# A change to a kernel

A Trainium2 kernel in Tile for eight cores. Each change is traced through the code before it is run; then its result is given, and at the end why.

## The inputs

From the reference program:

~~~python
kernel_name = 'mk_hybrid_d1_jaxref_r4_33d7ad'
~~~

The reference program's inputs, by name, type and shape, before any split over the cores:

~~~text
L0_attn_a_x: bfloat16 [8, 1024, 256]
L0_attn_a_wq: bfloat16 [256, 256]
L0_attn_a_bq: bfloat16 [256]
L0_attn_a_wk: bfloat16 [256, 256]
L0_attn_a_bk: bfloat16 [256]
L0_attn_a_wv: bfloat16 [256, 256]
L0_attn_a_bv: bfloat16 [256]
L0_attn_a_wo: bfloat16 [256, 256]
L0_attn_a_bo: bfloat16 [256]
L0_attn_a_w3d: bfloat16 [3, 256]
L0_attn_a_b3d: bfloat16 [3]
L0_attn_b_Wkqv: bfloat16 [16, 256, 48]
L0_attn_b_bkqv: bfloat16 [16, 48]
L0_ffn_W_r: bfloat16 [256, 256]
L0_ffn_W_k: bfloat16 [256, 256]
L0_ffn_W_v: bfloat16 [256, 256]
L0_ffn_mu_r: bfloat16 [256]
L0_ffn_mu_k: bfloat16 [256]
~~~

## The kernel

This version passes the check below.

~~~python
import concourse.bass as bass
import concourse.tile as tile
from concourse import mybir
F = mybir.ActivationFunctionType
A = mybir.AluOpType
AX = mybir.AxisListType
f32 = mybir.dt.float32
bf = mybir.dt.bfloat16
GROUPS = [list(range(8))]
EPS = 1e-5
LIMIT = 60.0
def input_shard_spec():
    return {"L0_attn_a_x": (("core_a", "core_b", "hbm"), None, None)}
class K:
    def __init__(self, tc, ins, outs):
        self.tc, self.nc, self.ins, self.outs = tc, tc.nc, ins, outs
    def dep(self, later, earlier, why="order"):
        self.tc.add_manual_dep(
            later.ins, earlier.ins.name,
            mybir.DependencyInfo(mybir.DependencyClass.NoSync, mybir.DependencyReason.DATA),
            reason=why)
    def cp(self, eng, out, in_):
        return self.nc.scalar.copy(out, in_) if eng == "a" else self.nc.vector.tensor_copy(out, in_)
    def load(self):
        nc, c, ins = self.nc, self.c, self.ins
        nc.scalar.preload_act_table_set("sqrt_and_others")
        x = ins["L0_attn_a_x"].rearrange("o (t p) d -> p (o t) d", p=128)
        self.x1 = c.tile([128, 8, 256], bf, name="x1")
        for b in range(4):
            nc.sync.dma_start(out=self.x1[:, 2 * b:2 * b + 2, :], in_=x[:, 2 * b:2 * b + 2, :])
        self.w3 = c.tile([3, 256], bf, name="w3")
        nc.gpsimd.dma_start(out=self.w3[:], in_=ins["L0_attn_a_w3d"][:, :])
        self.nat, self.cols = {}, {}
        def nat(n, key, eng):
            t = c.tile([128, 2, 256], bf, name="nat_" + n)
            eng.dma_start(out=t[:], in_=ins[key].rearrange("(c p) d -> p c d", p=128))
            self.nat[n] = t
        def col(n, key, eng):
            t = c.tile([128, 2], bf, name="col_" + n)
            eng.dma_start(out=t[:], in_=ins[key].rearrange("(c p) -> p c", p=128))
            self.cols[n] = t
        nat("wo", "L0_attn_a_wo", nc.scalar)
        nat("wv", "L0_attn_a_wv", nc.scalar)
        nat("wk", "L0_ffn_W_k", nc.scalar)
        nat("wr", "L0_ffn_W_r", nc.sync)
        nat("wz", "L0_ffn_W_v", nc.sync)
        col("muk", "L0_ffn_mu_k", nc.sync)
        col("mur", "L0_ffn_mu_r", nc.sync)
        col("bv", "L0_attn_a_bv", nc.sync)
        self.bo = c.tile([1, 256], bf, name="bo")
        nc.sync.dma_start(out=self.bo[:], in_=ins["L0_attn_a_bo"].rearrange("(o d) -> o d", o=1))
        self.wq_nat = c.tile([128, 2, 16, 48], bf, name="wq_nat")
        wsrc = ins["L0_attn_b_Wkqv"].rearrange("h (c p) f -> p c h f", p=128)
        for cc in range(2):
            nc.sync.dma_start(out=self.wq_nat[:, cc], in_=wsrc[:, cc])
        self.bk = c.tile([1, 16, 48], bf, name="bk")
        nc.sync.dma_start(out=self.bk[:], in_=ins["L0_attn_b_bkqv"].rearrange("(o h) f -> o h f", o=1))
    def consts(self):
        nc, c = self.nc, self.c
        self.ones = c.tile([128, 512], bf, name="ones")
        nc.vector.memset(self.ones[:], 1.0)
        idt = c.tile([128, 128], bf, name="idt")
        nc.vector.memset(idt[:], 1.0)
        nc.gpsimd.affine_select(idt[:], idt[:], pattern=[[1, 128]], compare_op=A.is_equal, fill=0.0,
                                base=0, channel_multiplier=-1)
        self.idt = idt
        self.mhalf = c.tile([128, 8], f32, name="mhalf")
        nc.vector.memset(self.mhalf[:], -0.5)
        self.negm = c.tile([128, 128], bf, name="negm")
        nc.vector.memset(self.negm[:], -1.0 / 256)
        self.RQ = c.tile([128, 8, 18], bf, name="RQ")
        self.RK = c.tile([128, 8, 18], bf, name="RK")
        nc.vector.memset(self.RQ[:], 1.0)
        nc.vector.memset(self.RK[:], 1.0)
        self.Vp = c.tile([128, 8, 257], bf, name="Vp")
        nc.vector.memset(self.Vp[:, :, 256:257], 1.0)
        self.rs1 = c.tile([128, 8], f32, name="rs1")
    def consts_late(self):
        nc, c = self.nc, self.c
        self.e0 = c.tile([128, 128], bf, name="e0")
        nc.gpsimd.memset(self.e0[:], 0.0)
        nc.gpsimd.memset(self.e0[0:1, :], 1.0)
        self.xnT = []
        for l in range(2):
            t = c.tile([128, 2, 1026], bf, name=f"xnT_f{l}")
            nc.gpsimd.memset(t[:, :, 0:2], 0.0)
            self.xnT.append(t)
        self.V = c.tile([128, 8, 16, 17], bf, name="V")
        nc.gpsimd.memset(self.V[:, :, :, 16:17], 1.0)
    def transposed(self, name):
        nc = self.nc
        src = self.nat[name]
        p = self.pm.tile([128, 2, 256], bf, tag="m", name="wT_ps")
        for dc in range(2):
            for cc in range(2):
                nc.tensor.transpose(p[:, cc, dc * 128:dc * 128 + 128], src[:, dc, cc * 128:cc * 128 + 128], self.idt[:])
        return p
    def weights_a(self):
        nc, c = self.nc, self.c
        p = self.pm.tile([128, 2, 4], bf, tag="m", name="w3_ps")
        for cc in range(2):
            nc.tensor.transpose(p[:, cc, 0:3], self.w3[:, cc * 128:cc * 128 + 128], self.idt[0:3, 0:3])
        w3T = c.tile([128, 2, 3], bf, name="w3T")
        nc.vector.tensor_copy(w3T[:], p[:, :, 0:3])
        p = self.pm.tile([128, 2, 3], f32, tag="m", name="w3c_ps")
        for cc in range(2):
            nc.tensor.matmul(p[:, cc, :], lhsT=self.idt[:], rhs=w3T[:, cc, :], start=True, stop=False)
            for c2 in range(2):
                nc.tensor.matmul(p[:, cc, :], lhsT=self.negm[:], rhs=w3T[:, c2, :], start=False, stop=c2 == 1)
        self.w3T = c.tile([128, 2, 3], bf, name="w3c")
        nc.vector.tensor_copy(self.w3T[:], p[:])
    def weights_vo1(self):
        nc, c = self.nc, self.c
        p = self.transposed("wo")
        self.woT = c.tile([128, 2, 256], bf, name="woT")
        nc.scalar.copy(self.woT[:], p[:])
    def weights_vo2(self):
        nc, c = self.nc, self.c
        woT = self.woT
        self.vo_ps = p = self.pm.tile([128, 2, 256], f32, tag="m", name="wvo_ps")
        for cc in range(2):
            for ec in range(2):
                nc.tensor.matmul(p[:, cc, :], lhsT=self.nat["wv"][:, ec, cc * 128:cc * 128 + 128], rhs=woT[:, ec, :],
                                 start=ec == 0, stop=ec == 1)
        self.wvo = c.tile([128, 2, 256], bf, name="wvo")
        nc.scalar.copy(self.wvo[:], p[:])
    def weights_vo3(self):
        nc, c = self.nc, self.c
        woT = self.woT
        for cc in range(2):
            p = self.pm.tile([128, 256], f32, tag="m", name="wvm_ps")
            nc.tensor.matmul(p[:], lhsT=self.idt[:], rhs=self.wvo[:, cc, :], start=True, stop=False)
            for c2 in range(2):
                nc.tensor.matmul(p[:], lhsT=self.negm[:], rhs=self.wvo[:, c2, :], start=False, stop=c2 == 1)
            if cc == 0:
                self.wvc = c.tile([128, 2, 256], bf, name="wvc")
            nc.scalar.copy(self.wvc[:, cc, :], p[:])
        pb = self.pm.tile([128, 256], f32, tag="m", name="ba_ps")
        bvb = c.tile([128, 2, 128], bf, name="bvb")
        nc.gpsimd.tensor_copy(bvb[:], self.cols["bv"][:, :, None].broadcast_to([128, 2, 128]))
        for ec in range(2):
            nc.tensor.matmul(pb[:], lhsT=bvb[:, ec, :], rhs=woT[:, ec, :], start=ec == 0, stop=False)
        nc.tensor.matmul(pb[:], lhsT=self.ones[0:1, 0:128], rhs=self.bo[:], start=False, stop=True)
        ba = c.tile([128, 256], f32, name="ba")
        nc.scalar.copy(ba[:], pb[:])
        self.ba = ba
    def x1bias(self, t):
        self.nc.gpsimd.tensor_tensor(self.x1b[:, t, :], self.x1[:, t, :], self.ba[:], A.add)
    def weights_ffn1(self, k):
        nc, c = self.nc, self.c
        n, mu = (("wk", "muk"), ("wr", "mur"))[k]
        m32 = c.tile([128, 2, 2], f32, name="mu_" + n)
        nc.gpsimd.tensor_copy(m32[:, 0, :], self.cols[mu][:])
        nc.gpsimd.tensor_scalar(m32[:, 1, :], self.cols[mu][:], -1.0, 1.0, A.mult, A.add)
        p = self.transposed(n)
        w = c.tile([128, 2, 2, 256], bf, name="fw_" + n)
        for s in range(2):
            for cc in range(2):
                nc.scalar.activation(w[:, s, cc, :], p[:, cc, :], F.Copy, scale=m32[:, s, cc:cc + 1])
        self.fw[n] = w
    def weights_ffn2(self):
        nc, c = self.nc, self.c
        p = self.transposed("wz")
        w = c.tile([128, 2, 256], bf, name="fw_wz")
        nc.scalar.activation(w[:], p[:], F.Copy, scale=0.5)
        self.fw["wz"] = w
    def weights_qkv(self):
        nc, c = self.nc, self.c
        self.wv_ = c.tile([128, 3, 2, 256], bf, name="wkqv")
        for f in range(3):
            for cc in range(2):
                nc.gpsimd.tensor_copy(self.wv_[:, f, cc].rearrange("p (h f) -> p h f", f=16),
                                      self.wq_nat[:, cc, :, 16 * f:16 * f + 16])
        self.bV = c.tile([128, 256], bf, name="bV")
        nc.gpsimd.memset(self.bV[:], 0.0)
        nc.gpsimd.tensor_copy(self.bV[0:1].rearrange("p (h f) -> p h f", f=16), self.bk[:, :, 32:48])
        bq = c.tile([1, 256], bf, name="bq")
        nc.gpsimd.tensor_copy(bq[:].rearrange("p (h f) -> p h f", f=16), self.bk[:, :, 16:32])
        pb = self.pm.tile([128, 2], f32, tag="m", name="bq_ps")
        for g in range(2):
            nc.tensor.matmul(pb[:, g:g + 1], lhsT=bq[:, 128 * g:128 * g + 128], rhs=self.e0[0:1, 0:1], start=True, stop=True)
        self.bQ = c.tile([128, 2], f32, name="bQ")
        nc.vector.tensor_scalar(self.bQ[:], pb[:], 0.25, None, A.mult)
    def head_masks(self):
        nc, c = self.nc, self.c
        ind = c.tile([128, 8], bf, name="ind")
        nc.gpsimd.memset(ind[:], 1.0)
        nc.gpsimd.affine_select(ind[:], ind[:], pattern=[[-16, 8]], compare_op=A.is_ge, fill=0.0, base=0,
                                channel_multiplier=1)
        nc.gpsimd.affine_select(ind[:], ind[:], pattern=[[16, 8]], compare_op=A.is_ge, fill=0.0, base=15,
                                channel_multiplier=-1)
        self.ind = ind
        self.ind4 = c.tile([128, 4], bf, name="ind4")
        nc.gpsimd.tensor_tensor(self.ind4[:], ind[:, 0:4], ind[:, 4:8], A.add)
    def head_masks2(self):
        nc, c = self.nc, self.c
        self.hm4 = c.tile([128, 4, 256], bf, name="hm4")
        nc.vector.tensor_copy(self.hm4[:], self.ind4[:, :, None].broadcast_to([128, 4, 256]))
    def head_masks3(self):
        nc, c = self.nc, self.c
        self.hm = c.tile([128, 8, 256], bf, name="hm")
        self.dep(nc.gpsimd.tensor_copy(self.hm[:], self.ind[:, :, None].broadcast_to([128, 8, 256])), self.lastpow)
    def stats(self, x, nt, rs=None):
        nc, w = self.nc, self.w
        st = w.tile([128, 2, 6], f32, tag="st", name="st")
        mv = w.tile([128, 2, 2], f32, tag="mv", name="mv")
        if rs is None:
            rs = w.tile([128, 2], f32, tag="rs", name="rs")
        ve = w.tile([128, 2], f32, tag="ve", name="ve")
        for t in range(nt):
            nc.vector.bn_stats(st[:, t, :], x[t])
        for t in range(nt):
            nc.vector.bn_aggr(mv[:, t, :], st[:, t, :])
        nc.vector.tensor_scalar(ve[:, 0:nt], mv[:, 0:nt, 1], EPS, None, A.add)
        self.lastpow = nc.gpsimd.tensor_tensor(rs[:, 0:nt], ve[:, 0:nt], self.mhalf[:, 0:nt], A.pow)
        return mv, rs
    def rawT(self, b):
        nc = self.nc
        p = self.pm.tile([128, 2, 256], bf, tag="m", name="xT_ps")
        for t in range(2):
            for cc in range(2):
                nc.tensor.transpose(p[:, cc, t * 128:t * 128 + 128], self.x1[:, 2 * b + t, cc * 128:cc * 128 + 128], self.idt[:])
        self.cp("a", self.aT[:, :, 256 * b:256 * b + 256], p[:])
    def pos(self):
        nc, w = self.nc, self.w
        nt = 8
        p = self.pm.tile([128, nt, 3], f32, tag="m", name="pos_ps")
        for t in range(nt):
            for cc in range(2):
                a = 128 * t
                nc.tensor.matmul(p[:, t, :], lhsT=self.aT[:, cc, a:a + 128], rhs=self.w3T[:, cc], start=cc == 0, stop=cc == 1)
        Q, R = self.RQ, self.RK
        Qv = Q[:, :, 0:12].rearrange("p t (a b j) -> p t a b j", a=2, b=2)
        Rv = R[:, :, 0:12].rearrange("p t (a b j) -> p t b a j", a=2, b=2)
        pr = w.tile([128, nt, 3], f32, tag="pr", name="pr")
        nc.vector.tensor_tensor(pr[:], p[:], self.rs1[:, :, None].broadcast_to([128, nt, 3]), A.mult)
        pb = pr[:, :, None, :].broadcast_to([128, nt, 2, 3])
        pt = w.tile([128, nt, 3], f32, tag="ptl", name="ptl")
        pq = w.tile([128, nt, 3], f32, tag="pq", name="pq")
        sv = w.tile([128, nt, 1], f32, tag="sv", name="sv")
        sr = w.tile([128, nt, 1], f32, tag="sr", name="sr")
        nc.vector.tensor_copy(Qv[:, :, 0], pb)
        nc.vector.tensor_tensor(Qv[:, :, 1], pb, Qv[:, :, 0], A.subtract)
        nc.vector.tensor_tensor(pt[:], Qv[:, :, 0, 0], Qv[:, :, 1, 0], A.add)
        nc.vector.tensor_scalar(Rv[:, :, 0], Qv[:, :, 0], -2.0, None, A.mult)
        nc.vector.tensor_tensor(pq[:], pt[:], pt[:], A.mult)
        nc.vector.tensor_scalar(Rv[:, :, 1], Qv[:, :, 1], -2.0, None, A.mult)
        nc.vector.reduce_sum(sv[:], pq[:], axis=AX.X)
        nc.vector.tensor_copy(Q[:, :, 12:13], sv[:])
        nc.vector.tensor_tensor(sr[:], sv[:], Q[:, :, 12:13], A.subtract)
        nc.vector.tensor_copy(Q[:, :, 13:14], sr[:])
        nc.vector.tensor_tensor(Q[:, :, 14:15], sr[:], Q[:, :, 13:14], A.subtract)
        nc.vector.tensor_copy(R[:, :, 15:18], Q[:, :, 12:15])
    def posT(self, b):
        nc = self.nc
        ps = self.pm.tile([18, 2, 256], bf, tag="m", name="posT_ps")
        for t in range(2):
            i = 2 * b + t
            nc.tensor.transpose(ps[:, 0, 128 * t:128 * t + 128], self.RQ[:, i], self.idt[:])
            nc.tensor.transpose(ps[:, 1, 128 * t:128 * t + 128], self.RK[:, i], self.idt[:])
        self.cp("d" if b % 2 == 0 else "a", self.RT[:, :, 256 * b:256 * b + 256], ps[:])
    def g_vproj(self, b, e):
        nc = self.nc
        p = self.pm.tile([128, 2, 256], f32, tag="m", name="vp_ps")
        for t in range(2):
            for cc in range(2):
                nc.tensor.matmul(p[:, t, :], lhsT=self.aT[:, cc, 256 * b + 128 * t:256 * b + 128 * t + 128],
                                 rhs=self.wvc[:, cc, :], start=cc == 0, stop=cc == 1)
        yield 1024, 0
        for t in range(2):
            i = 2 * b + t
            if e == "a":
                nc.scalar.activation(self.Vp[:, i, 0:256], p[:, t, :], F.Copy, scale=self.rs1[:, i:i + 1])
            else:
                nc.vector.tensor_scalar(self.Vp[:, i, 0:256], p[:, t, :], self.rs1[:, i:i + 1], None, A.mult)
        self.E(e, 662, 528)
    def dist(self, b):
        nc, w = self.nc, self.w
        n = 512 * b + 384
        d = self.c.tile([128, n], f32, name=f"dist{b}")
        out = []
        blocks = [(j, 256 * b, 256, 256 * j) for j in range(2 * b + 1)] + [(2 * b + 1, 256 * b + 128, 128, 256 * (2 * b + 1))]
        for lo in range(0, n, 1024):
            hi = min(n, lo + 1024)
            s = self.ps.tile([128, 1024], f32, tag="sc", name="sq_ps")
            for (j, q0, nq, off) in blocks:
                if lo <= off < hi:
                    nc.tensor.matmul(s[:, off - lo:off - lo + nq], lhsT=self.RT[:, 1, 128 * j:128 * j + 128],
                                     rhs=self.RT[:, 0, q0:q0 + nq], start=True, stop=True)
            nc.vector.tensor_scalar(d[:, lo:hi], s[:, 0:hi - lo], 0.0, None, A.max)
            out.append(nc.scalar.activation(d[:, lo:hi], d[:, lo:hi], F.Sqrt))
        self.d[b] = d
        return out
    def expa(self, b):
        nc = self.nc
        n = 512 * b + 384
        P = self.c.tile([128, n], bf, name=f"Pa{b}")
        out = [nc.scalar.activation(P[:], self.d[b][:], F.Exp, scale=-0.25)]
        for t in range(2):
            off = 256 * (2 * b) if t == 0 else 256 * (2 * b + 1)
            self.gate = nc.gpsimd.affine_select(P[:, off:off + 128], P[:, off:off + 128], pattern=[[1, 128]], compare_op=A.is_ge,
                                    fill=0.0, base=0, channel_multiplier=-1)
        self.Pa[b] = P
        return out
    def g_ava(self, i0, nt):
        nc, w = self.nc, self.w
        for i in range(i0, i0 + nt):
            b, t = i // 2, i % 2
            P = self.Pa[b]
            o = self.pm.tile([128, 257], f32, tag="m", name="oa_ps")
            for j in range(i + 1):
                off = 256 * j + 128 * t if j <= 2 * b else 256 * j
                nc.tensor.matmul(o[:], lhsT=P[:, off:off + 128], rhs=self.Vp[:, j, :], start=j == 0, stop=j == i)
                if j % 3 == 2 and j < i:
                    yield 768, 0
            yield 257 * (i % 3 + 1), 0
            rd = w.tile([128, 1], f32, tag="rd", name="rd")
            nc.vector.reciprocal(rd[:], o[:, 256:257])
            nc.vector.scalar_tensor_tensor(self.x2[:, i, :], o[:, 0:256], rd[:], self.x1b[:, i, :], A.mult, A.add)
            self.D(620)
    def D(self, ns, after=0.0):
        self.tD = max(self.tD, self.pe + 100, after) + ns + 50
        return self.tD
    def C(self, ns, after=0.0):
        self.tA = max(self.tA, self.pe + 120, after) + ns
        return self.tA
    def E(self, eng, d, a):
        return (self.C(a) if eng == "a" else self.D(d)) + 120
    def g_ln(self, x, nt, dst, e):
        ms = self.stats(x, nt)
        yield 0, self.D(480 * nt + 200) + 600 + 160 * nt
        nc, w = self.nc, self.w
        mv, rs = ms
        p = self.pm.tile([128, 2, 256], bf, tag="m", name="lnT_ps")
        xns = []
        for t in range(nt):
            xn = w.tile([128, 256], bf, tag="xn", name="xn")
            nc.vector.tensor_scalar(xn[:], x[t], mv[:, t, 0:1], rs[:, t:t + 1], A.subtract, A.mult)
            xns.append(xn)
        yield 0, self.D(256 * nt) + 100
        for t in range(nt):
            for cc in range(2):
                nc.tensor.transpose(p[:, cc, t * 128:t * 128 + 128], xns[t][:, cc * 128:cc * 128 + 128], self.idt[:])
        yield 256 * nt, 0
        self.cp(e, dst, p[:, :, 0:nt * 128])
        yield 0, self.E(e, 198 + 66 * nt, 478)
    def g_ffn(self, l, xin, xout, i0, nt, e):
        nc, w = self.nc, self.w
        T = self.xnT[l]
        n = nt * 128
        t0 = 2 + 128 * i0
        yield from self.g_ln([xin[:, i0 + t, :] for t in range(nt)], nt, T[:, :, t0:t0 + n], e)
        while self.shifted[l, "in"] < i0:
            yield 0, self.pe + 100
        self.shifted[l, "in"] = i0 + nt
        pk = self.pm.tile([128, 2, 256], f32, tag="m", name="k_ps")
        q = 0
        for m in range(2):
            for s in range(2):
                for cc in range(2):
                    nc.tensor.matmul(pk[:, m, 0:n], lhsT=self.fw["wk"][:, s, cc, 128 * m:128 * m + 128],
                                     rhs=T[:, cc, t0 - s:t0 - s + n], start=(s == 0 and cc == 0), stop=(s == 1 and cc == 1))
                    q += n
                    if q >= 768:
                        yield q, 0
                        q = 0
        kr = w.tile([128, 2, n], bf, tag="kr", name="kr")
        if e == "a":
            nc.scalar.activation(kr[:], pk[:, :, 0:n], F.Relu)
            r0 = self.C(51 + 0.833 * 2 * n)
        else:
            nc.vector.tensor_scalar(kr[:], pk[:, :, 0:n], 0.0, None, A.max)
        k2 = w.tile([128, 2, n], bf, tag="k2", name="k2")
        if e == "a" and nt == 1:
            nc.scalar.activation(k2[:], kr[:], F.Square)
            rk = self.C(264) + 200
        else:
            nc.vector.tensor_tensor(k2[:], kr[:], kr[:], A.mult)
            rk = self.D(335, r0 + 120 if e == "a" else self.D(598)) + 100
        pr = self.pm.tile([128, 2, 256], f32, tag="m", name="r_ps")
        for t in range(nt):
            for s in range(2):
                for cc in range(2):
                    a = t0 - s + 128 * t
                    nc.tensor.matmul(pr[:, t, :], lhsT=T[:, cc, a:a + 128], rhs=self.fw["wr"][:, s, cc, :],
                                     start=(s == 0 and cc == 0), stop=(s == 1 and cc == 1))
                    q += 256
                    if q >= 768:
                        yield q, 0
                        q = 0
        yield q, 0
        th = w.tile([128, nt, 256], bf, tag="th", name="th")
        act = nc.scalar.activation(th[:], pr[:, 0:nt, :], F.Tanh, scale=0.5)
        if l == 0:
            self.later.append(act)
        rt = self.C(478)
        yield 0, rk
        pv = self.pm.tile([128, 2, 256], f32, tag="m", name="v_ps")
        for t in range(nt):
            for m in range(2):
                nc.tensor.matmul(pv[:, t, :], lhsT=k2[:, m, 128 * t:128 * t + 128], rhs=self.fw["wz"][:, m, :],
                                 start=m == 0, stop=m == 1)
            yield 512, 0
        u = w.tile([128, nt, 256], bf, tag="u", name="u")
        nc.vector.scalar_tensor_tensor(u[:], th[:], 1.0, pv[:, 0:nt, :], A.add, A.mult)
        nc.vector.tensor_tensor(xout, u[:], xin[:, i0:i0 + nt, :], A.add)
        self.D(300 * nt + 168 * nt + 100, rt + 100)
    def g_qkv(self, i0, nt, e):
        nc = self.nc
        n = 128 * nt
        sl = slice(128 * i0, 128 * i0 + n)
        yield from self.g_ln([self.x3[:, i0 + t, :] for t in range(nt)], nt, self.bT[:, :, sl], e)
        wk, wq, wv = self.wv_[:, 0], self.wv_[:, 1], self.wv_[:, 2]
        pq = self.pm.tile([128, 2, 256], f32, tag="m", name="qq_ps")
        for g in range(2):
            for cc in range(2):
                nc.tensor.matmul(pq[:, g, 0:n], lhsT=wq[:, cc, 128 * g:128 * g + 128], rhs=self.bT[:, cc, sl],
                                 start=cc == 0, stop=cc == 1)
            yield 2 * n, 0
        q = self.qall[:, :, sl]
        for g in range(2):
            if e == "a" and g == 1:
                nc.scalar.activation(q[:, g, :], pq[:, g, 0:n], F.Identity, bias=self.bQ[:, g:g + 1], scale=0.25)
            else:
                nc.vector.tensor_scalar(q[:, g, :], pq[:, g, 0:n], 0.25, self.bQ[:, g:g + 1], A.mult, A.add)
        rq = self.D(2 * n + 130)
        s4 = slice(128 * (i0 - 4), 128 * (i0 - 4) + n)
        if i0 < 4:
            for g in range(2):
                nc.vector.tensor_tensor(self.QT4[:, g, :, sl], q[:, g][:, None, :].broadcast_to([128, 4, n]), self.hm4[:, :, 0:n], A.mult)
                rq = self.D(2.15 * n + 60)
        else:
            for g in range(2):
                nc.vector.tensor_tensor(self.QT[:, g, :, s4], q[:, g][:, None, :].broadcast_to([128, 8, n]), self.hm[:, :, 0:n], A.mult)
                rq = self.D(4.3 * n + 60)
        pk = self.pm.tile([128, 2, 256], f32, tag="m", name="kk_ps")
        for g in range(2):
            for cc in range(2):
                nc.tensor.matmul(pk[:, g, 0:n], lhsT=wk[:, cc, 128 * g:128 * g + 128], rhs=self.bT[:, cc, sl],
                                 start=cc == 0, stop=cc == 1)
            yield 2 * n, 0
        self.cp(e, self.KT[:, :, sl], pk[:, :, 0:n])
        rq = max(rq, self.E(e, 300 * nt, 51 + 214 * nt))
        p = self.pm.tile([128, 2, 256], f32, tag="m", name="vv_ps")
        for t in range(nt):
            a = 128 * (i0 + t)
            for cc in range(2):
                nc.tensor.matmul(p[:, t, :], lhsT=self.bT[:, cc, a:a + 128], rhs=wv[:, cc, :], start=cc == 0, stop=False)
            nc.tensor.matmul(p[:, t, :], lhsT=self.e0[:], rhs=self.bV[:], start=False, stop=True)
            yield 768, 0
        self.cp(e, self.V[:, i0:i0 + nt, :, 0:16], p[:, 0:nt].rearrange("p t (h f) -> p t h f", f=16))
        yield 0, max(rq, self.E(e, 300 * nt, 51 + 214 * nt)) + 100
    def g_layer1(self, i0, nt, e):
        b = i0 // 2
        if i0 % 2 == 0:
            yield from self.g_vproj(b, e)
            if b not in self.Pa:
                self.later.extend(self.expa(b))
            if b == 0:
                self.later.extend(self.expa(1) + self.expa(2))
                self.C(2107)
                self.weights_ffn1(1)
                self.weights_ffn2()
                self.run_pe(1024, 1024)
                self.C(1910)
            yield 0, self.C(430 * (b + 1)) + 850
            if b:
                self.x1bias(2 * b)
                self.x1bias(2 * b + 1)
        while any(k not in self.Pa for k in range(b + 1)):
            yield 0, self.pe + 100
        yield from self.g_ava(i0, nt)
        yield from self.g_ffn(0, self.x2, self.x3[:, i0:i0 + nt, :], i0, nt, e)
        if i0 == 2:
            self.head_masks3()
        yield from self.g_qkv(i0, nt, e)
        self.done.update(range(i0, i0 + nt))
    def steps(self):
        out = []
        for i in range(8):
            for g in range(2):
                for jj in range(i + 1):
                    out.append((i, i if jj == 0 else jj - 1, g))
        return out
    def score(self, st, rowtiled):
        i, j, g = st
        nc = self.nc
        qs, ks = slice(128 * i, 128 * i + 128), slice(128 * j, 128 * j + 128)
        s = self.ps.tile([128, 2, 512], f32, tag="sc", name="s_ps")
        if i >= 4:
            qs = slice(128 * (i - 4), 128 * (i - 4) + 128)
        if rowtiled or i < 4:
            for m in range(2):
                rows = slice(64 * m, 64 * m + 64)
                q = self.QT4[rows, g, :, qs] if i < 4 else self.QT[rows, g, 4 * m:4 * m + 4, qs]
                nc.tensor.matmul(s[:, m, :], lhsT=self.KT[rows, g, ks], rhs=q,
                                 start=True, stop=True, tile_position=(64 * m, 0))
            self.run_pe(0, 512, 535)
        else:
            for m in range(2):
                nc.tensor.matmul(s[:, m, :], lhsT=self.KT[:, g, ks], rhs=self.QT[:, g, 4 * m:4 * m + 4, qs],
                                 start=True, stop=True)
            self.run_pe(1024, 1024)
        return s
    def expb(self, st, s):
        i, j, g = st
        nc = self.nc
        p = self.pp.tile([128, 8, 128], bf, tag="p", name="p")
        nc.scalar.activation(p[:].rearrange("p h q -> p (h q)"), s[:].rearrange("p m n -> p (m n)"), F.Exp)
        if j == i:
            nc.gpsimd.affine_select(p[:], p[:], pattern=[[0, 8], [1, 128]], compare_op=A.is_ge, fill=0.0, base=0,
                                    channel_multiplier=-1)
        return p
    def avb(self, st, p):
        i, j, g = st
        nc, w = self.nc, self.w
        if self.avcnt.get(i, 0) == 0:
            self.av = self.pa.tile([128, 16, 17], f32, tag="av", name="av")
        n = self.avcnt.get(i, 0)
        self.avcnt[i] = n + 1
        total = 2 * (i + 1)
        av = self.av
        for q in range(8):
            h = 8 * g + q
            nc.tensor.matmul(av[:, h, :], lhsT=p[:, q, :], rhs=self.V[:, j, h, :],
                             start=n == 0 and q == 0, stop=n == total - 1 and q == 7, skip_group_check=True)
        if n == total - 1:
            rd = w.tile([128, 16], f32, tag="rdb", name="rdb")
            nc.vector.reciprocal(rd[:], av[:, :, 16])
            o = w.tile([128, 256], bf, tag="ob", name="ob")
            nc.vector.tensor_tensor(o[:].rearrange("p (h f) -> p h f", f=16), av[:, :, 0:16],
                                    rd[:, :, None].broadcast_to([128, 16, 16]), A.mult)
            nc.vector.tensor_tensor(self.x4[:, i, :], o[:], self.x3[:, i, :], A.add)
            self.D(1000)
            self.tiles_done.add(i)
    def g_out(self, cc, k, i0, nt):
        yield from self.g_ffn(1, self.x4, self.x5[k][:], i0, nt, "d")
        self.gather(cc, k, i0, nt)
    def run_pe(self, cols, count, ns=0.0):
        t0 = self.pe
        self.hist = [x for x in self.hist if x[0] > t0 - 3413]
        warm = sum(x[1] for x in self.hist) >= 3100
        self.pe += cols * (0.52 if warm else 0.84) + ns * (0.62 if warm else 1.0)
        self.hist.append((self.pe, count))
    def count(self):
        return sum(x[1] for x in self.hist if x[0] > self.pe - 3413)
    def dummy(self, out=None):
        if out is None:
            if self.fill is None:
                self.fill = self.ps.tile([128, 256], f32, tag="sc", name="fill")
            out = self.fill[:]
        self.nc.tensor.matmul(out, lhsT=self.idt[:], rhs=self.x1[:, 0, :], start=True, stop=True)
        self.run_pe(256, 256)
    def main(self, cc):
        self.done, self.tiles_done, self.avcnt, self.fill = set(), set(), {}, None
        steps = self.steps()
        self.pe = self.tA = self.tD = 0.0
        self.hist = []
        self.shifted = {(0, "in"): 0, (1, "in"): 0}
        work = [[self.g_layer1(i0, nt, "a" if i0 < 4 else "d"), 0.0, k]
                for k, (i0, nt) in enumerate(((0, 1), (1, 1), (2, 2), (4, 2), (6, 2)))]
        outs = list(enumerate(self.chunks))
        pend = []
        free = [0.0, 0.0]
        nexts = 0
        self.nb = 0
        while work or nexts < len(steps) or pend or outs:
            while outs and all(t in self.tiles_done for t in range(outs[0][1][0], sum(outs[0][1]))):
                k, (i0, nt) = outs.pop(0)
                work.append([self.g_out(cc, k, i0, nt), self.pe, 10 + k])
            cand = []
            if nexts < len(steps) and steps[nexts][0] in self.done:
                cand.append((free[0], 0, None))
            if pend:
                cand.append((min(x[0] for x in pend), 1, None))
            for it in work[:4]:
                cand.append((it[1], 2 + it[2], it))
            ready = [x for x in cand if x[0] <= self.pe]
            if not ready:
                t = min(x[0] for x in cand)
                if nexts == 0 and t - self.pe > 120 and self.count() < 3900:
                    self.dummy()
                else:
                    self.pe = t
                continue
            _, kind, it = min(ready, key=lambda x: x[1])
            if kind == 0:
                st = steps[nexts]
                nexts += 1
                if 7 in self.done:
                    if self.nb < 8:
                        self.bound_piece(self.nb)
                    elif self.nb == 8:
                        self.bound()
                    elif self.nb == 10:
                        self.bound_send(cc)
                    self.nb += 1
                if nexts == len(steps) - 4:
                    self.bound_read()
                sc = self.score(st, self.count() > 4000)
                self.tA = max(self.tA, self.pe + 150) + 904
                free = [free[1], self.tA + 120]
                p = self.expb(st, sc)
                pend.append([self.tA + (1300 if st[0] == st[1] else 120), st, p])
            elif kind == 1:
                x = min(pend, key=lambda x: x[0])
                pend.remove(x)
                self.avb(x[1], x[2])
                self.run_pe(0, 136, 230)
            else:
                try:
                    cols, after = next(it[0])
                    if cols:
                        self.run_pe(cols, cols)
                    it[1] = after
                except StopIteration:
                    work.remove(it)
        loads, (self.unsafe,) = self.nc.values_load_multi_w_load_instructions(self.fi[0:1, 0:1], min_val=0, max_val=128)
        for x in loads:
            if x.ins.engine == mybir.EngineType.SP:
                self.dep(x, self.stored)
    def bound_piece(self, k):
        nc = self.nc
        src, sl = (self.qall, self.KT)[k // 4], slice(256 * (k % 4), 256 * (k % 4) + 256)
        nc.vector.reduce_max(self.mx[:, k // 4, :, k % 4:k % 4 + 1], src[:, :, sl], axis=AX.X, apply_absolute_value=True)
    def bound(self):
        nc, w = self.nc, self.w
        m = w.tile([128, 2, 2, 1], f32, tag="mxa", name="mxa")
        nc.vector.reduce_max(m[:], self.mx[:], axis=AX.X)
        pr = w.tile([128, 2], bf, tag="mxp", name="mxp")
        nc.vector.tensor_tensor(pr[:], m[:, 0, :, 0], m[:, 1, :, 0], A.mult)
        self.mxp = pr
        self.bd = self.c.tile([128, 8, 16], bf, name="bd")
        self.dep(nc.gpsimd.tensor_copy(self.bd[:], self.hm[:, :, 0:16]), self.lastpow)
    def bound_send(self, cc):
        nc, w = self.nc, self.w
        p = self.pm.tile([128, 2], f32, tag="m", name="bnd_ps")
        nc.tensor.matmul(p[:], lhsT=self.bd[:].rearrange("p h f -> p (h f)"), rhs=self.mxp[:], start=True, stop=True)
        nc.vector.tensor_scalar(self.flag[:], p[:], LIMIT, None, A.is_gt)
        recv = cc.sems[len(self.chunks)]
        inc = cc.remote_dma_broadcast_einops(self.flags[:], self.flag[:], remote_sem=recv, repeat="R p f -> S p R f")
        cc.wait_inc(recv, inc, acquire=[self.flags[:]])
    def bound_read(self):
        nc, c = self.nc, self.c
        p = self.pm.tile([1, 16], f32, tag="m", name="flg_ps")
        nc.tensor.matmul(p[:], lhsT=self.ones[:, 0:1], rhs=self.flags[:].rearrange("p r f -> p (r f)"), start=True, stop=True)
        f = c.tile([1, 1], f32, name="flg")
        nc.vector.reduce_max(f[:], p[:], axis=AX.X)
        self.fi = c.tile([1, 1], mybir.dt.int32, name="fi")
        nc.vector.tensor_copy(self.fi[:], f[:])
    def safe_tile(self, i):
        nc, w = self.nc, self.w
        n = 128 * i + 128
        av = self.pa.tile([128, 16, 17], f32, tag="av", name="avs")
        for h in range(16):
            g, hh = h // 8, h % 8
            s = self.ps.tile([128, 1024], f32, tag="sc", name="ss_ps")
            for lo in range(0, n, 512):
                hi = min(n, lo + 512)
                if i < 4:
                    m = hh // 4
                    rows = slice(64 * m, 64 * m + 64)
                    nc.tensor.matmul(s[:, lo:hi], lhsT=self.QT4[rows, g, hh % 4, 128 * i:n], rhs=self.KT[rows, g, lo:hi],
                                     start=True, stop=True, tile_position=(64 * m, 0))
                else:
                    nc.tensor.matmul(s[:, lo:hi], lhsT=self.QT[:, g, hh, 128 * (i - 4):n - 512], rhs=self.KT[:, g, lo:hi],
                                     start=True, stop=True)
            sb = self.d[3]
            nc.vector.tensor_copy(sb[:, 0:n], s[:, 0:n])
            nc.gpsimd.affine_select(sb[:, 128 * i:n], sb[:, 128 * i:n], pattern=[[-1, 128]], compare_op=A.is_ge,
                                    fill=-3e38, base=0, channel_multiplier=1)
            m = w.tile([128, 1], f32, tag="sm", name="sm")
            nc.vector.reduce_max(m[:], sb[:, 0:n], axis=AX.X, negate=True)
            pb = self.Pa[3]
            nc.scalar.activation(pb[:, 0:n], sb[:, 0:n], F.Exp, bias=m[:])
            pt = self.pm.tile([128, 1024], bf, tag="m", name="spT_ps")
            for j in range(i + 1):
                nc.tensor.transpose(pt[:, 128 * j:128 * j + 128], pb[:, 128 * j:128 * j + 128], self.idt[:])
            pT = self.Pa[2]
            nc.scalar.copy(pT[:, 0:n], pt[:, 0:n])
            for j in range(i + 1):
                nc.tensor.matmul(av[:, h, :], lhsT=pT[:, 128 * j:128 * j + 128], rhs=self.V[:, j, h, :],
                                 start=h == 0 and j == 0, stop=h == 15 and j == i, skip_group_check=True)
        rd = w.tile([128, 16], f32, tag="rdb", name="rds")
        nc.vector.reciprocal(rd[:], av[:, :, 16])
        o = w.tile([128, 256], bf, tag="ob", name="os")
        nc.vector.tensor_tensor(o[:].rearrange("p (h f) -> p h f", f=16), av[:, :, 0:16],
                                rd[:, :, None].broadcast_to([128, 16, 16]), A.mult)
        nc.vector.tensor_tensor(self.x4[:, i, :], o[:], self.x3[:, i, :], A.add)
    def safe(self):
        nc, tc = self.nc, self.tc
        self.shifted[1, "in"] = 0
        for i in range(8):
            self.safe_tile(i)
        with tc.collective(replica_groups=GROUPS, shared_outs=[self.again[:]], sems=1) as cc:
            for b in range(4):
                for _ in self.g_ffn(1, self.x4, self.x5s[:, 2 * b:2 * b + 2, :], 2 * b, 2, "d"):
                    pass
            inc = cc.remote_dma_broadcast_einops(self.again[:], self.x5s[:].rearrange("p t d -> p (t d)"),
                                                 remote_sem=cc.sems[0], repeat="R p f -> S p R f")
            cc.wait_inc(cc.sems[0], inc, acquire=[self.again[:]])
            o = self.outs[0].rearrange("b (t p) d -> p b t d", p=128)
            for t in range(8):
                nc.sync.dma_start(out=o[:, :, t, :], in_=self.again[:, :, 256 * t:256 * t + 256])
    def gather(self, cc, idx, i0, nt):
        nc = self.nc
        recv = cc.sems[idx]
        ev = self.every[idx]
        x5 = self.x5[idx]
        inc = cc.remote_dma_broadcast_einops(ev[:], x5[:].rearrange("p t d -> p (t d)"), remote_sem=recv,
                                             repeat="R p f -> S p R f")
        cc.wait_inc(recv, inc, acquire=[ev[:]])
        o = self.outs[0].rearrange("b (t p) d -> p b t d", p=128)
        for t in range(nt):
            self.stored = nc.sync.dma_start(out=o[:, :, i0 + t, :], in_=ev[:, :, 256 * t:256 * t + 256])
    def run(self):
        tc, nc = self.tc, self.nc
        with tc.tile_pool(name="c", bufs=1) as self.c, tc.tile_pool(name="w", bufs=3) as self.w, \
                tc.tile_pool(name="pp", bufs=4) as self.pp, \
                tc.tile_pool(name="ps", bufs=2, space=bass.MemoryType.PSUM) as self.ps, \
                tc.tile_pool(name="pa", bufs=1, space=bass.MemoryType.PSUM) as self.pa, \
                tc.tile_pool(name="pm", bufs=3, space=bass.MemoryType.PSUM) as self.pm:
            c = self.c
            self.load()
            self.consts()
            self.aT = c.tile([128, 2, 1024], bf, name="aT")
            self.bT = c.tile([128, 2, 1024], bf, name="bT")
            self.RT = c.tile([18, 2, 1024], bf, name="RT")
            self.x1b = c.tile([128, 8, 256], bf, name="x1b")
            self.x2 = self.x1b
            self.x3 = c.tile([128, 8, 256], bf, name="x3")
            self.x4 = c.tile([128, 8, 256], bf, name="x4")
            self.KT = c.tile([128, 2, 1024], bf, name="KT")
            self.QT = c.tile([128, 2, 8, 512], bf, name="QT")
            self.QT4 = c.tile([128, 2, 4, 512], bf, name="QT4")
            self.d, self.Pa, self.fw = {}, {}, {}
            self.chunks = chunks = [(0, 2), (2, 2), (4, 2), (6, 1), (7, 1)]
            self.x5 = [c.tile([128, nt, 256], bf, name=f"x5_{k}") for k, (_, nt) in enumerate(chunks)]
            self.qall = c.tile([128, 2, 1024], bf, name="qall")
            self.mx = c.tile([128, 2, 2, 4], f32, name="mx")
            self.flag = c.tile([128, 2], bf, name="flag")
            self.flags = c.tile([128, 8, 2], bf, name="flags")
            self.x5s = self.x1
            self.again = nc.dram_tensor("again", [128, 8, 2048], bf)
            self.every = [c.tile([128, 8, nt * 256], bf, name=f"every{k}") for k, (_, nt) in enumerate(chunks)]
            sqs = []
            xs = [[self.x1[:, 2 * b + t, :] for t in range(2)] for b in range(4)]
            rs = [self.rs1[:, 2 * b:2 * b + 2] for b in range(4)]
            with tc.manual_schedule():
                fill = self.ps.tile([128, 512], f32, tag="sc", name="fill0")
                def dummies(n):
                    for _ in range(n):
                        nc.tensor.matmul(fill[:], lhsT=self.ones[:, 0:128], rhs=self.ones[:], start=True, stop=True)
                dummies(4)
                self.stats(xs[0], 2, rs[0])
                self.rawT(0)
                self.rawT(1)
                self.stats(xs[1], 2, rs[1])
                self.weights_a()
                self.rawT(2)
                self.rawT(3)
                for b in range(2, 4):
                    self.stats(xs[b], 2, rs[b])
                self.head_masks()
                self.pos()
                self.weights_vo1()
                dummies(2)
                self.weights_vo2()
                self.weights_ffn1(0)
                self.weights_vo3()
                dummies(2)
                for b in range(4):
                    self.posT(b)
                self.consts_late()
                self.x1bias(0)
                self.x1bias(1)
                for b in range(4):
                    sqs += self.dist(b)
                self.head_masks2()
                self.weights_qkv()
            self.later = []
            E = mybir.EngineType
            with tc.collective(replica_groups=GROUPS, shared_outs=[e[:] for e in self.every] + [self.flags[:]],
                               sems=len(chunks) + 1) as cc:
                with tc.manual_schedule(engines={E.PE, E.Activation}):
                    self.main(cc)
                for t in self.later:
                    for q in sqs:
                        self.dep(t, q)
            with tc.If(self.unsafe > 0):
                self.safe()
def kernel(tc, ins, outs):
    K(tc, ins, outs).run()
~~~

## The check

Each version is built for the chip and then run in the instruction-level simulator with its race detector on. The run must end, and the outputs must be finite and agree with the reference within bounds. A version can fail by a data race, a semaphore race, a deadlock, NaN or inf, wrong values, a read of memory that it has not written, or a refusal by the build. The simulator fills memory that was never written with NaN and refuses most reads of bytes that still belong to an earlier tile. Tile gives a tile its slot at its first write; tiles of one tag take their slots in the order in which the code first writes them, while other ready work may be reordered; a deadlock over slots is found when the kernel is built.

## Change 1, to the kernel above

~~~diff
--- before.py
+++ after.py
@@ -782,7 +782,7 @@
             E = mybir.EngineType
             with tc.collective(replica_groups=GROUPS, shared_outs=[e[:] for e in self.every] + [self.flags[:]],
                                sems=len(chunks) + 1) as cc:
-                with tc.manual_schedule(engines={E.PE, E.Activation}):
+                with tc.manual_schedule(engines={E.PE, E.Activation, E.DVE}):
                     self.main(cc)
                 for t in self.later:
                     for q in sqs:
~~~

### Trace

1. The single hunk alters `tc.manual_schedule(engines={E.PE, E.Activation})` to `{E.PE, E.Activation, E.DVE}` around `self.main(cc)`. No buffer, bank, tag, shape, index or semaphore line changes. What it touches is the issue order of every VectorE instruction traced by `main`, now taken as the order in which the generators emit it.

2. Data edges. Could a VectorE read now come ahead of its writer? The trace emits each writer before its reader: `bn_stats`, `bn_aggr`, then `ve`, then the gpsimd `pow` into `rs`, then `xn`. Program order is one legal order of those edges, and cross-engine waits are still generated. The Trainium skill says VectorE is a strict FIFO but that its drain does not protect a same-engine read after write; those waits come from tracked accesses, which the hunk does not remove. Values do not change.

3. Manual edges. Could `dep` form a cycle with the pinned queue? `self.dep(t, q)` runs from `sqs` (traced in the first block) to `self.later`, both on ScalarE. `head_masks3` and `bound` tie gpsimd copies to `lastpow`, which is traced earlier. `self.dep(x, self.stored)` concerns only SP loads. Every edge points backwards in the trace, so none closes a cycle.

4. Slots are the real question. With VectorE pinned, a tile whose slot is freed only by a later VectorE instruction can stop the queue. Tags with a lifetime inside one generator step (`st`, `rd`, `u`, `kr`, `rdb`, `ob`) are written and last read without a yield between them, so successive tiles are released in trace order.

5. `mv` and `rs`, three slots, are held across `yield 0, self.D(480 * nt + 200) + 600 + 160 * nt`. `work[:4]` admits four generators. Would four stand between `stats` and `xn` together? First trips by the model's clocks: k=0 runs `g_vproj(0)`, the exponentials and `weights_ffn1(1)`, and sleeps to about 6800. k=1 does `g_ava(1,1)` and `stats` near 2900, resuming near 4400. k=2 sleeps to about 8200 and k=3 to about 9500. k=1 writes its `xn` before k=0 reaches `stats` near 7800. k=2 and k=3 then have seven and eleven average matmuls before their own `stats`. Their phases are staggered: two live `mv` tiles, perhaps three. Four is not shown on these trips.

6. `xn`, three slots, two per generator when nt=2. Suppose A has written two and sleeps, and B writes two. B's second `xn` waits for a transpose of A, which sits on PE later in the trace. Does PE reach it? A's transposes need A's `xn` tiles, which precede B's on VectorE. PE work in between would have to need a VectorE instruction after B's second `xn` for a cycle, for instance a new `av` tile (one slot) after `reciprocal` and the multiply. The sleep is only `self.D(256 * nt) + 100`, and A's resume time usually lies before B's. The cycle needs several coincidences; it stays possible, not established.

7. `pm`, three slots. Every yield while a `pm` tile is partly written has `after` 0, so the generator stays ready and only a lower k, or score and avb work, goes ahead of it. The nest is a stack with at most one such tile per generator. Reaching a fourth needs three nested preemptions; with partly written tiles the PE order alone would already block there, whatever VectorE does. A finished tile waiting at its last yield for a VectorE read is the only new exposure, and it needs the same depth.

8. `th` and `k2` live from `tanh` and the square to `pv` and `u`. `while self.shifted[l, "in"] < i0` makes the generators enter the FFN in order, which spreads these tiles. The later `g_out` items have keys 10 and up and start only as each chunk's `tiles_done` is complete, so they overlap little. `g_out` items of later chunks wait for many score steps.

9. Tail: `bound_piece` to `bound_read` and the register loads come after the producers they use. `safe()` lies outside the block, so its order is untouched. The `flag` compare precedes the remote broadcast in the trace, and that edge remains.

10. Weighing: races, values and unwritten reads have no new source, since only order tightens and the edges stay. The riskiest new access is the second `xn` write on a pinned queue; it is closed by A's transposes depending only on earlier VectorE work, short of an unlucky `av` or `pm` coincidence. The forecast is a pass, with a slot deadlock at build as the alternative.

Verdict before the run: it passes the check (chance of passing: 61 in 100).

### Result

The version deadlocked.

~~~text
concourse.bass_interp.DeadlockException: Deadlock detected!
Tile xn_1197 (needed by I-1198, InstTensorScalarPtr from kernel.py::338) is waiting for a slot of tag 'xn' (without tag= or offset=, a tile's tag is its name) of pool 'w' (bufs=3); all of that tag's slots are held by xn_1190, xn_1192, xn_1195.
Tile lnT_ps_1189 (needed by I-1264, InstMatmult from kernel.py::343) is waiting for a slot of tag 'm' of pool 'pm' (bufs=3); all of that tag's slots are held by kk_ps_1237, qq_ps_1220, vv_ps_1256.
If the tiles on a line above must be live at the same time, raise bufs= for their tag or give some of them another tag.
Core 0, ins I-1233, InstTensorScalarPtr from kernel.py::425 deadlocked waiting for instruction I-1198, InstTensorScalarPtr from kernel.py::338 to start in instruction I-1233
Core 0, ins I-1234, InstTensorScalarPtr from kernel.py::425 deadlocked waiting for instruction I-1233, InstTensorScalarPtr from kernel.py::425 to start in instruction I-1234
Core 0, ins I-1235, InstTensorTensor from kernel.py::434 deadlocked waiting for instruction I-1233, InstTensorScalarPtr from kernel.py::425 to complete in instruction I-1235
Core 0, ins I-1235, InstTensorTensor from kernel.py::434 deadlocked waiting for instruction I-1234, InstTensorScalarPtr from kernel.py::425 to start in instruction I-1235
Core 0, ins I-1236, InstTensorTensor from kernel.py::434 deadlocked waiting for instruction I-1235, InstTensorTensor from kernel.py::434 to start in instruction I-1236
Core 0, ins I-1251, InstReciprocal from kernel.py::529 deadlocked waiting for instruction I-1236, InstTensorTensor from kernel.py::434 to start in instruction I-1251
Core 0, ins I-1253, InstTensorTensor from kernel.py::531 deadlocked waiting for instruction I-1251, InstReciprocal from kernel.py::529 to complete in instruction I-1253
Core 0, ins I-1254, InstTensorTensor from kernel.py::533 deadlocked waiting for instruction I-1253, InstTensorTensor from kernel.py::531 to complete in instruction I-1254
[cut]
~~~

## Trying a fix

Step 6, with step 10's `pm` coincidence: B's second `xn` is xn_1197 (I-1198), A's transpose is I-1264, needing lnT_ps_1189. The `pm` holders qq_ps_1220, kk_ps_1237 and vv_ps_1256 wait behind I-1233. Four generators need eight `xn` slots and four of each sleeping tag.

~~~diff
--- before.py
+++ after.py
@@ -204,7 +204,7 @@
         nc, w = self.nc, self.w
         st = w.tile([128, 2, 6], f32, tag="st", name="st")
-        mv = w.tile([128, 2, 2], f32, tag="mv", name="mv")
+        mv = self.w4.tile([128, 2, 2], f32, tag="mv", name="mv")
         if rs is None:
-            rs = w.tile([128, 2], f32, tag="rs", name="rs")
+            rs = self.w4.tile([128, 2], f32, tag="rs", name="rs")
         ve = w.tile([128, 2], f32, tag="ve", name="ve")
         for t in range(nt):
@@ -335,5 +335,5 @@
         xns = []
         for t in range(nt):
-            xn = w.tile([128, 256], bf, tag="xn", name="xn")
+            xn = self.w4.tile([128, 256], bf, tag=f"xn{t}", name="xn")
             nc.vector.tensor_scalar(xn[:], x[t], mv[:, t, 0:1], rs[:, t:t + 1], A.subtract, A.mult)
             xns.append(xn)
@@ -371,5 +371,5 @@
         else:
             nc.vector.tensor_scalar(kr[:], pk[:, :, 0:n], 0.0, None, A.max)
-        k2 = w.tile([128, 2, n], bf, tag="k2", name="k2")
+        k2 = self.w4.tile([128, 2, n], bf, tag="k2", name="k2")
         if e == "a" and nt == 1:
             nc.scalar.activation(k2[:], kr[:], F.Square)
@@ -390,5 +390,5 @@
                         q = 0
         yield q, 0
-        th = w.tile([128, nt, 256], bf, tag="th", name="th")
+        th = self.w4.tile([128, nt, 256], bf, tag="th", name="th")
         act = nc.scalar.activation(th[:], pr[:, 0:nt, :], F.Tanh, scale=0.5)
         if l == 0:
@@ -717,4 +717,5 @@
         tc, nc = self.tc, self.nc
         with tc.tile_pool(name="c", bufs=1) as self.c, tc.tile_pool(name="w", bufs=3) as self.w, \
+                tc.tile_pool(name="w4", bufs=4) as self.w4, \
                 tc.tile_pool(name="pp", bufs=4) as self.pp, \
                 tc.tile_pool(name="ps", bufs=2, space=bass.MemoryType.PSUM) as self.ps, \
~~~

`work[:4]` admits four generators, each holding at most one `mv`, `rs`, `k2`, `th` and one `xn` per `t`; four slots per tag then never wait for a later VectorE instruction. VectorE stays pinned. The patch adds about 4.6 KiB per partition to about 198 KiB, under 208 KiB. The remaining risks are another reservation in SBUF and a fourth `pm` tile under nested preemption, a fault that this one could hide. Chance of passing: 80 in 100.

The patched version passed the check.

The pass confirms that the wait cycle is gone with VectorE still pinned; the patched version was not run on a chip. "wait behind I-1233" is loose to the point of error for one tile: qq_ps_1220 is what I-1233 and I-1234 read. The patch cures the fault and spends SBUF. This pass does not show that the `mv`, `rs`, `k2` and `th` edits were needed.

## Why change 1 failed

A slot is taken at first write, so `lnT_ps` competes for `m` only at the transposes, although `g_ln` creates it before `xn`. With `e == "d"` VectorE evacuates all three `m` tiles of one `g_qkv`. Before change 1 VectorE was not in `engines`, so ready evacuations could be ordered ahead of a blocked `xn` write. The slots waited for are in the message. That the order before change 1 could differ is inferred from `engines=` and from the pass of the version before it.

On a chip. The build stops while the instructions are being ordered, so no program exists and nothing reaches a chip.

The trace in hindsight. Step 6 found the right tag and pictured "B's second `xn` waits for a transpose of A", but its one example of a blocker was the `av` tile. It left out A's own `lnT_ps`.

Step 7 is the false step: it says of a finished tile that waits for a VectorE read that "it needs the same depth" as the partly written tiles. A single `g_qkv` writes `pq`, `pk` and `p` in succession. If their VectorE reads sit behind a blocked `xn`, one generator fills all three `m` slots. Listing these tiles against `bufs=3`, together with the priority of a lower key in `min(ready, key=lambda x: x[1])`, would have shown it.

Step 10 inherits the error when it has A's transposes "depending only on earlier VectorE work": they also need a `pm` slot. Step 5's worry about `mv` and `rs` is not what the message reports, and the patched version does not show that they needed more slots.

To carry over. When an engine is added to `manual_schedule(engines=...)`, check each tile that it writes before a sleeping `yield` against every pool slot its release needs, counting finished PSUM tiles whose evacuations now queue behind that write.
